# A change to a kernel

A Trainium2 kernel in raw Bass. Each change is traced through the code before it is run; then its result is given, and at the end why.

## The inputs

The reference program's inputs, by name, type and shape:

~~~text
x: float32 [12500, 128]
src: int32 [412500]
dst: int32 [412500]
edge_attr_64: float32 [412500, 64]
L0_gnn_W_in: float32 [128, 128]
L0_gnn_b_in: float32 [128]
L0_gnn_W_out: float32 [128, 128]
L0_gnn_b_out: float32 [128]
L0_gnn_w_ih: float32 [384, 256]
L0_gnn_w_hh: float32 [384, 128]
L0_gnn_b_ih: float32 [384]
L0_gnn_b_hh: float32 [384]
L1_gnn_W1: float32 [320, 128]
L1_gnn_b1: float32 [128]
L1_gnn_W2: float32 [128, 128]
L1_gnn_b2: float32 [128]
L1_gnn_Wa: float32 [64, 1]
L1_gnn_ba: float32 [1]
~~~

## The kernel

This version passes the check below. Parts that the changes do not touch are left out, as marked.

~~~python
import concourse.bass as bass
from concourse import mybir
import numpy as np
F32 = mybir.dt.float32
I32 = mybir.dt.int32
BF16 = mybir.dt.bfloat16
ALU = mybir.AluOpType
ACT = mybir.ActivationFunctionType
AXX = mybir.AxisListType.X
P = 128
N, D, E, BOND = 12500, 128, 412500, 64
NB = -(-N // P)
# ... lines 13 to 15 left out
BK = HU * HV
TP = 125
TT = E // TP
assert TP * TT == E and BK >= NB
RING = 16
# ... lines 21 to 24 left out
assert SLOTS >= (E + NB * (P - 1)) // P
SG = 27
SCOLS = P * SG
assert SCOLS >= SLOTS + RING
HS = SLOTS // 2
SIDE = HS * P
A_TURNS, B_TURNS = 112, 110
S_TURNS = A_TURNS + B_TURNS
assert A_TURNS * RING >= (SIDE + NB * (P - 1)) // P
assert B_TURNS * RING >= (E - SIDE + 2 * NB * (P - 1)) // P
SG_S = A_TURNS * RING // P
S_COLS = 2 * P * SG_S
assert S_COLS >= S_TURNS * RING + RING
QW = 4
QUADROWS = QW * P
QPS = 5
QSTEPS = HS // HALF
QSIDE = QSTEPS // 2 * QPS
assert QSIDE >= (SIDE + NB * (QUADROWS - 1)) // QUADROWS
assert QSIDE >= (E - SIDE + NB * (P - 1) + NB * (QUADROWS - 1)) // QUADROWS
SG_Q = 5
Q_COLS = QSIDE + P * SG_Q
assert P * SG_Q >= QSIDE + QPS
MIX = 16
assert MIX >= HALF + QPS and (QSTEPS + 1) * MIX <= S_COLS
HC, CG = 110, 5
HSTEPS = TT // HC
assert HSTEPS * HC == TT and HSTEPS % 2 == 0 and HC % CG == 0 and CG * HU <= P
PT = 10
PIECES = 3 * D
XW = PIECES // 2
IDS = BOND
XS = IDS + 2
REC = XS + D + 1
WIN = REC - BOND
SRC_NONE, DST_NONE = NB * P, 16000
# ... lines 61 to 66 stand in the diff
CROWS = 110
RINGW = 8800
class Chain:
    def __init__(self, engine, sem):
        self.engine, self.sem, self.base, self.turn, self.per, self.n = engine, sem, 0, 0, 0, 0
    def loop(self, turn, per):
        self.turn, self.per, self.n = turn, per, 0
    def end(self, turns):
        assert self.n == self.per, (self.n, self.per)
        self.base += turns * self.per
        self.turn, self.per, self.n = 0, 0, 0
    def mark(self, instruction):
        instruction.then_inc(self.sem, 1)
        self.n += 1
        if self.per == 0:
            self.base += 1
            self.n = 0
            return self.base
        return self.n
    def wait(self, mark=None):
        if self.per == 0:
            self.engine.wait_ge(self.sem, self.base if mark is None else mark)
        else:
            mark = self.n if mark is None else mark
            self.engine.wait_ge(self.sem, self.turn * self.per + (self.base + mark))
    def link(self, instruction):
        self.mark(instruction)
        self.wait()
class Core:
    def __init__(self, nc, ins, out):
        self.nc, self.ins, self.out = nc, ins, out
        def sb(name, shape, dt=F32):
            return nc.alloc_sbuf_tensor(name, shape, dt)
        self.consts = sb("consts", [P, 3 * P + SG + SG_S + SG_Q])
        self.iota = self.consts[:, 0:P]
        self.ident = self.consts[:, P:2 * P]
# ... lines 103 to 106 left out
        self.before = sb("before", [P, P], BF16)
        self.after = sb("after", [P, P], BF16)
        self.ident_b = sb("ident_b", [P, P], BF16)
        self.ones = sb("ones", [P, P], BF16)
        self.ones_f = sb("ones_f", [P, P])
# ... lines 112 to 115 left out
        self.p3_b = self.p3_flat.bitcast(BF16).rearrange("p (b d) -> p b d", d=PIECES)
        self.acc = sb("acc", [P, NB + 1, D + 1])
        self.acc_flat = self.acc[:, :, :].rearrange("p a b -> p (a b)")
        self.ring = sb("ring", [P, RINGW])
# ... lines 120 to 129 left out
        self.sum_out = self.p3_flat[:, 0:(NB + 1) * (D + 1)].rearrange("p (b d) -> p b d", d=D + 1)
        self.spare = self.p3_flat[:, (NB + 1) * (D + 1):(NB + 1) * XW]
        self.bank = [nc.alloc_psum_tensor(f"bank{n}", [P, 512], F32) for n in range(8)]
        self.iota_p = self.bank[7][:, 0:P]
        def dram(name, shape, dt=F32):
            return nc.dram_tensor(name, shape, dt).ap()
# ... lines 136 to 138 left out
        self.x_pad = dram("x_padded", [NPAD, D])
# ... lines 140 to 151 left out
    def part(self, first, words):
        return self.ring[:, first:first + words]
    def sem(self, name):
        self.stage_sems.append(self.nc.alloc_semaphore(name))
        return self.stage_sems[-1]
    def sems(self, name, n):
        return [self.sem(f"{name}{k}") for k in range(n)]
    def weight(self, n, width=D, part=P):
        return self.w[0:part, n * D:n * D + width]
W_IN, W_OUT, W_IH1, W_IH2, W_HH, W_1A, W_1B, W_2, W_1C, W_A = 0, 1, 2, 5, 8, 11, 12, 13, 14, 15
B_IH, B_HH, B_1 = 0, 3, 6
def load_constants_and_count(c):
    nc, ins = c.nc, c.ins
# ... lines 165 to 167 left out
    s_flag, s_cs, s_step, s_viol = c.sem("flag_sum"), c.sem("counts_copied"), c.sem("count_steps"), c.sem("violations")
# ... lines 169 to 173 left out
    after = scratch[:, 7000:7000 + TT // 2].bitcast(BF16)
# ... lines 175 to 189 left out
    with nc.Block() as block:
        @block.sync
        def _(sp):
            sp.dma_start(raw[:, 0, 0:TT], ins["src"].rearrange("(p t) -> p t", p=TP)).then_inc(s_ids, 16)
            sp.dma_start(raw[:, 1, 0:TT], ins["dst"].rearrange("(p t) -> p t", p=TP)).then_inc(s_ids, 16)
            sp.wait_ge(s_fill, 1)
            with nc.allow_non_contiguous_dma(reason="one id per partition"):
                sp.dma_start(raw[0:TP - 1, 1, TT:TT + 1],
                             ins["dst"].rearrange("(p t) -> p t", p=TP)[1:TP, 0:1]).then_inc(s_edge, 16)
            sp.wait_ge(s_pads, 1)
            sp.dma_start(c.ids_d[E:E + P, :], pad_ids).then_inc(s_out, 16)
            for edges in c.edges:
                sp.dma_start(edges[SIDE:SIDE + QUADROWS, :].rearrange("(p k) r -> p k r", k=QW),
                             blank.unsqueeze(1).to_broadcast([P, QW, REC])).then_inc(s_out, 16)
            sp.dma_start(c.bond_d[E:E + P, :], blank_x[:, 0:BOND]).then_inc(s_out, 16)
            sp.dma_start(c.x_pad[N:NPAD, :], blank_x[0:NPAD - N, :]).then_inc(s_out, 16)
# ... lines 206 to 296 left out
def make_slot_tables(c, jobs, label):
    nc = c.nc
    s_in, s_step, s_made, s_out = (c.sem(label + "_counts_in"), c.sem(label + "_steps"), c.sem(label + "_made"),
# ... lines 300 to 304 left out
    upto, zero, rest = c.part(0, BK), c.part(128, BK), c.part(256, BK)
    with nc.Block() as block:
# ... lines 307 to 321 left out
        def _(dve):
            step = Chain(dve, s_step)
            step.link(nc.vector.memset(zero, 0.0))
            for k, (row, slotno, tables, col, limit, shift_by) in enumerate(jobs):
# ... lines 326 to 329 left out
                nodes = c.part(512, sg).bitcast(BF16)[:, 0:sg]
# ... lines 331 to 357 left out
def sort_by_dst(c):
    nc = c.nc
    s_step, s_h, s_rank, s_pos = c.sem("sort_steps"), c.sem("sort_hot"), c.sem("sort_ranks"), c.sem("sort_positions")
    s_run, s_go, s_bond = c.sem("sort_run_in"), c.sem("sort_go"), c.sem("sort_bonds_in")
# ... lines 362 to 439 left out
    s_in, s_hi, s_rem, s_mid, s_low, s_zero = (c.sem("x_in"), c.sem("x_high"), c.sem("x_rest"), c.sem("x_mid"),
                                               c.sem("x_low"), c.sem("x_zero"))
# ... lines 442 to 485 left out
def sum_in_first(c):
    nc = c.nc
    s_tab, s_ready, s_zero, s_step, s_go = (c.sem("p_tables"), c.sem("p_iota"), c.sem("p_zeroed"), c.sem("p_steps"),
                                            c.sem("p_go"))
# ... lines 490 to 493 left out
    PAIRS, BANKS, W = RING // 2, 4, D + 1
    gath = c.part(0, RING * W).rearrange("p (k r) -> p k r", k=RING)
    top = RING * W
# ... lines 497 to 630 left out
def sort_records(c):
    nc = c.nc
    s_tab, s_run, s_first, s_step = c.sem("r_tables"), c.sem("r_run_in"), c.sem("r_first"), c.sem("r_steps")
    s_ids, s_bond, s_sc = c.sems("r_ids_in", RING), c.sems("r_bonds_in", RING), c.sems("r_scattered", RING)
    s_idf, s_hot, s_t, s_tc = c.sem("r_ids_read"), c.sem("r_hot"), c.sem("r_turned"), c.sem("r_turned_copied")
    s_rank, s_read, s_x, s_xv, s_pos, s_go = (c.sem("r_ranks"), c.sem("r_ranks_read"), c.sem("r_x_done"),
                                              c.sem("r_x_copied"), c.sem("r_positions"), c.sem("r_go"))
    QUADS, BK1 = RING // QUAD, NB + 1
    rec = c.part(0, RING * REC).rearrange("p (k r) -> p k r", k=RING)
    top = RING * REC
# ... lines 641 to 659 left out
    turned = [c.bank[1 + n][:, 0:QUAD * P // 2].bitcast(BF16).rearrange("p (k b) -> p k b", k=QUAD) for n in range(2)]
    found = [c.bank[3 + n][:, :].rearrange("p (k d) -> p k d", k=QUAD) for n in range(2)]
    with nc.Block() as block:
# ... lines 663 to 696 left out
        def _(dve):
# ... lines 698 to 719 left out
            def place(i, q):
                g, ks = q // 2, slice(QUAD * q, QUAD * (q + 1))
                dve.wait_ge(s_rank, i * QUADS + (q + 1))
                for j in range(QUAD):
                    nc.vector.tensor_tensor_reduce(
                        junk[:, j, :], ranks[:, j, :], hist[g][:, QUAD * q % HALF + j, :], 1.0, 0.0, ALU.mult, ALU.add,
                        posf[:, q, j:j + 1]).then_inc(s_read, 1)
                for k in range(QUAD * q, QUAD * (q + 1)):
                    dve.wait_ge(s_sc[k], 16 * i)
                dve.wait_ge(s_read, i * RING + QUAD * (q + 1))
                nc.vector.tensor_copy(pos[:, ks], posf[:, q, :]).then_inc(s_pos, 1)
# ... lines 731 to 739 left out
        def _(pe):
# ... lines 741 to 743 left out
            def count(weights, j, q):
                hot_src = hist[q // 2][:, QUAD * q % HALF + j, :]
                return nc.tensor.matmul(ranks[:, j, :], weights[:, :], hot_src, start=False, stop=False,
                                        skip_group_check=True)
# ... lines 748 to 823 left out
def sum_rest(c):
    nc = c.nc
    s_zero, s_step, s_go = c.sem("s_zeroed"), c.sem("s_steps"), c.sem("s_go")
# ... lines 827 to 830 left out
    PAIRS, IN_BANKS, W = RING // 2, 2, D + 1
    GROUPS = ((0, 3), (3, QPS))
    gath = c.part(0, RING * W).rearrange("p (k r) -> p k r", k=RING)
    top = RING * W
# ... lines 835 to 845 left out
    with nc.Block() as block:
        @block.sync
        def _(sp):
            def load_ids(u, g):
                starts = slot_values(c, mybir.EngineType.SP, D_STARTS, u * HALF + HS, HALF)
                sp.wait_ge(s_idx, u + 1)
                for k, start in zip(range(g * HALF, (g + 1) * HALF), starts):
                    sp.dma_start(ids[:, k, :], c.ids_d[bass.ds(start, P), :]).then_inc(s_ids[g], 16)
# ... lines 854 to 872 left out
        def _(dve):
            step = Chain(dve, s_step)
            nc.vector.memset(gath[:, :, D:W], 1.0).then_inc(s_zero, 1)
            nc.vector.memset(c.sum_out, 0.0).then_inc(s_zero, 1)
            dve.wait_ge(s_zero, 2)
            def prepare_in(i, g, ahead=0):
                a, b = g * HALF, (g + 1) * HALF
                dve.wait_ge(s_ids[g], i * (16 * HALF) + 16 * HALF * (ahead + 1))
# ... lines 881 to 883 left out
                step.wait()
                nc.vector.tensor_tensor(hot_in[:, a:b, :], lo_in.unsqueeze(2).to_broadcast([P, HALF, P]),
                                        c.iota_p.unsqueeze(1).to_broadcast([P, HALF, P]), ALU.is_equal).then_inc(s_hot_in, 1)
            def prepare_out(i, g, h, ahead=0):
                a, b = GROUPS[h]
                lo = lo_out[:, a * QW:b * QW]
                dve.wait_ge(s_win[2 * g + h], i * (16 * (b - a)) + 16 * (b - a) * (ahead + 1))
# ... lines 891 to 897 left out
            def add_in(u, r, blocks):
                dve.wait_ge(s_agg_in, u * (PAIRS // 2) + (PAIRS + r + 1))
                for k in range(2 * r, 2 * r + 2):
                    to = c.acc[:, bass.ds(blocks[k], 1), :].rearrange("p o d -> p (o d)")
                    dve.wait_ge(s_acc_in, u * HALF + (k + 2 * IN_BANKS))
                    nc.vector.tensor_tensor(to, in_bank[r % IN_BANKS][:, k % 2 * W:(k % 2 + 1) * W], to,
                                            ALU.add).then_inc(s_acc_in, 1)
            def add_out(u, j, blocks):
                dve.wait_ge(s_agg_out, u * QPS + (2 * QPS + j + 1))
                to = c.sum_out[:, bass.ds(blocks[HALF + j], 1), :].rearrange("p o d -> p (o d)")
                dve.wait_ge(s_acc_out, u * QPS + (j + QPS))
                nc.vector.tensor_tensor(to, out_bank[j], to, ALU.add).then_inc(s_acc_out, 1)
# ... lines 910 to 933 left out
        def _(pool):
            pool.wait_ge(s_zero, 2)
            with pool.Fori(0, HS // RING) as i:
                for g in range(2):
                    pool.wait_ge(s_idx, i * 2 + (g + 3))
                    pool.wait_ge(s_agg_in, i * PAIRS + PAIRS // 2 * (g + 1))
                    pool.sem_inc(s_go, 1)
                    for k in range(g * HALF, (g + 1) * HALF):
                        pool.indirect_dma_start(
                            out=gath[:, k, 0:D], out_offset=None, in_=c.ins["x"],
# ... lines 944 to 946 left out
        def _(pe):
            pe.sem_inc(s_idx, 2)
            pe.sem_inc(s_agg_in, PAIRS)
            pe.sem_inc(s_agg_out, 2 * QPS)
            pe.sem_inc(s_acc_in, 2 * IN_BANKS)
            pe.sem_inc(s_acc_out, QPS)
            pe.wait_ge(s_zero, 2)
            def sum_out(u, g, j):
                for h, (a, b) in enumerate(GROUPS):
                    if j == a:
                        pe.wait_ge(s_hot_out, u * 2 + (h + 1))
                pe.wait_ge(s_acc_out, u * QPS + (j + 1))
                for k in range(QW):
                    last = nc.tensor.matmul(out_bank[j], hot_out[:, j * QW + k, :], win[:, g * QPS + j, k, 2:2 + W],
                                            start=(k == 0), stop=(k == QW - 1))
                last.then_inc(s_agg_out, 1)
            def sum_in(i, g, r):
                u = 2 * i + g
                if r == 0:
                    pe.wait_ge(s_hot_in, u + 1)
                pe.wait_ge(s_acc_in, u * HALF + (2 * r + 2))
                for k in range(2 * r, 2 * r + 2):
                    pe.wait_ge(s_g[g * HALF + k], 16 * i + 16)
                    last = nc.tensor.matmul(in_bank[r % IN_BANKS][:, k % 2 * W:(k % 2 + 1) * W], hot_in[:, g * HALF + k, :],
                                            gath[:, g * HALF + k, :], start=True, stop=True)
                last.then_inc(s_agg_in, 1)
            with pe.Fori(0, QSTEPS // 2) as i:
                for g in range(2):
                    u = 2 * i + g
                    sum_out(u, g, 0)
                    sum_in(i, g, 0)
                    sum_out(u, g, 1)
                    sum_out(u, g, 2)
                    sum_in(i, g, 1)
                    sum_out(u, g, 3)
                    sum_in(i, g, 2)
                    sum_out(u, g, 4)
                    sum_in(i, g, 3)
# ... lines 985 to 1037 stand in the diff
            step = Chain(dve, s_step)
# ... lines 1039 to 1130 stand in the diff
            nc.tensor.matmul(c.bank[2][:, 0:3 * D], col_in, c.weight(W_IH1, 3 * D), start=True, stop=False,
                             skip_group_check=True)
            nc.tensor.matmul(c.bank[2][:, 0:3 * D], col_out, c.weight(W_IH2, 3 * D), start=False, stop=False,
                             skip_group_check=True)
            nc.tensor.matmul(c.bank[2][:, 0:2 * D], third, row(B_HH, 2 * D), start=False, stop=False,
                             skip_group_check=True)
# ... lines 1137 to 1218 stand in the diff
                for n in range(2):
                    b = 2 * i + n
# ... lines 1221 to 1227 stand in the diff
                pool.wait_ge(s_hout[n], 8 * NB)
                pool.wait_ge(s_qout[n], 8 * NB)
def messages(c):
    nc = c.nc
    s_zero, s_step, s_go = c.sem("m_zeroed"), c.sem("m_steps"), c.sem("m_go")
    s_ld, s_g = c.sems("m_loaded", RING), c.sems("m_gathered", RING)
    s_idx, s_hot, s_t, s_tc, s_x = c.sem("m_index"), c.sem("m_onehot"), c.sem("m_transposed"), c.sem("m_t_copied"), c.sem("m_pre_done")
    s_pre, s_w, s_msg, s_agg, s_acc = c.sem("m_pre_added"), c.sem("m_weights"), c.sem("m_msg"), c.sem("m_sum_done"), c.sem("m_added")
    EW = BOND + 2
    top = RING * EW
    edge = c.part(0, top).rearrange("p (k r) -> p k r", k=RING)
    gath = c.part(top, RING * (D + 1)).rearrange("p (k d) -> p k d", d=D + 1)
    top += RING * (D + 1)
    msg = c.part(top, RING * (D + 1)).rearrange("p (k d) -> p k d", d=D + 1)
    top += RING * (D + 1)
    onehot = c.part(top, RING * P).rearrange("p (k d) -> p k d", d=P)
    top += RING * P
    hot_t = [c.part(top + n * (QUAD * P // 2), QUAD * P // 2).bitcast(BF16) for n in range(2)]
    top += QUAD * P
    bond_t = [c.part(top + n * QUAD * P, QUAD * P)[0:BOND, :] for n in range(2)]
    assert top + 2 * QUAD * P <= RINGW
    lo = [c.small[:, 16 + 8 * g:24 + 8 * g] for g in range(2)]
    gidx = [c.small[:, 64 + 8 * g:72 + 8 * g].bitcast(I32) for g in range(2)]
    t_bank, b_bank, x_bank, sums = c.bank[0:2], c.bank[2:4], c.bank[4:6], c.bank[6:8]
    PAIRS, QUADS = RING // 2, RING // QUAD
    with nc.Block() as block:
        @block.sync
        def _(sp):
            for edges, first, last in ((c.edges[0], 0, A_TURNS), (c.edges[1], A_TURNS, S_TURNS + 1)):
                with sp.Fori(first, last) as i:
                    for g in range(2):
                        starts = slot_values(c, mybir.EngineType.SP, S_STARTS, i * RING + g * HALF, HALF)
                        for k, start in zip(range(g * HALF, (g + 1) * HALF), starts):
                            if k % QUAD == 0:
                                sp.wait_ge(s_t, i * QUADS + (k // QUAD + 1))
                            sp.dma_start(edge[:, k, :], edges[bass.ds(start, P), 0:EW]).then_inc(s_ld[k], 16)
        def find(dve, step, i, g):
# ... lines 1265 to 1268 left out
            step.link(nc.vector.tensor_tensor(lo[g], edge[:, a:b, IDS], c.blk_s[:, bass.ds(i * RING + a, HALF)],
                                              ALU.subtract))
# ... lines 1271 to 1275 left out
        def _(dve):
            step = Chain(dve, s_step)
            nc.vector.memset(c.acc[:, :, :], 0.0).then_inc(s_zero, 1)
            nc.vector.memset(gath[:, :, D:D + 1], 0.0).then_inc(s_zero, 1)
            nc.vector.memset(c.p3[:, NB, :], 0.0).then_inc(s_zero, 1)
            dve.wait_ge(s_zero, 3)
# ... lines 1282 to 1285 left out
            def add_gathered(i, q):
# ... lines 1287 to 1289 left out
                for h in range(2):
                    rows = gath[:, QUAD * q + 2 * h:QUAD * q + 2 * h + 2, :]
                    x = x_bank[h][:, 0:2 * (D + 1)].rearrange("p (k d) -> p k d", k=2)
                    nc.vector.tensor_tensor(rows[:, :, 0:D], x[:, :, 0:D], rows[:, :, 0:D], ALU.add).then_inc(s_pre, 1)
                    nc.vector.tensor_copy(rows[:, :, D], x[:, :, D]).then_inc(s_pre, 1)
            add_gathered(0, 0)
            with dve.Fori(0, S_TURNS) as i:
                step.loop(i, 2)
                def add_sums(q):
                    for r in range(2 * q, 2 * q + 2):
                        dve.wait_ge(s_agg, i * PAIRS + (r + 1))
                        for j in range(2):
                            k = 2 * r + j
                            dst = c.acc[:, bass.ds(blocks[k % HALF], 1), :].rearrange("p o d -> p (o d)")
                            nc.vector.tensor_tensor(dst, sums[r % 2][:, j * (D + 1):(j + 1) * (D + 1)], dst,
                                                    ALU.add).then_inc(s_acc, 1)
# ... lines 1306 to 1324 left out
        def _(pool):
            pool.wait_ge(s_zero, 3)
            def gather(i, q):
# ... lines 1328 to 1331 left out
                pool.sem_inc(s_go, 1)
# ... lines 1333 to 1342 left out
        def _(pe):
            pe.sem_inc(s_t, QUADS)
            pe.sem_inc(s_msg, RING)
            pe.sem_inc(s_acc, 4)
            pe.sem_inc(s_pre, 4)
            pe.wait_ge(s_zero, 3)
            def transposes(i, q, first=False):
                pe.wait_ge(s_hot, i * RING + QUAD * (q + 1))
                if not first:
                    pe.wait_ge(s_tc, i * (2 * QUADS) + 2 * (q - 1))
                for j in range(QUAD):
                    pe.wait_ge(s_ld[QUAD * q + j], 16 * i + 16)
                for j in range(QUAD):
                    nc.tensor.transpose(t_bank[q % 2][:, j * P:(j + 1) * P], onehot[:, QUAD * q + j, :], c.ident)
                for j in range(QUAD):
                    last = nc.tensor.transpose(b_bank[q % 2][0:BOND, j * P:(j + 1) * P],
                                               edge[:, QUAD * q + j, 0:BOND], c.ident)
                last.then_inc(s_t, 1)
            def products(i, q):
                blocks = slot_values(c, mybir.EngineType.PE, S_BLOCKS, i * RING + QUAD * q, QUAD)
                pe.wait_ge(s_tc, i * (2 * QUADS) + 2 * (q + 1))
                for j in range(QUAD):
                    if j % 2 == 0:
                        pe.wait_ge(s_pre, i * (4 * QUADS) + (4 * q + j + 2))
                    out = x_bank[j // 2][:, (j % 2) * (D + 1):(j % 2 + 1) * (D + 1)]
                    bond, hot = bond_t[q % 2][:, j * P:(j + 1) * P], hot_t[q % 2][:, j * P:(j + 1) * P]
                    nc.tensor.matmul(out, bond, c.weight(W_1C, D + 1, BOND), start=True, stop=False,
                                     skip_group_check=True)
                    p = c.p3_b[:, bass.ds(blocks[j], 1), :].rearrange("p o d -> p (o d)")
                    nc.tensor.matmul(out[:, 0:D], hot, p[:, 0:D], start=False, stop=False, skip_group_check=True)
                    nc.tensor.matmul(out[:, 0:D], hot, p[:, D:2 * D], start=False, stop=False,
                                     skip_group_check=True)
                    last = nc.tensor.matmul(out[:, 0:D], hot,
p[:, 2 * D:3 * D],
                                            start=False, stop=True, skip_group_check=True)
                last.then_inc(s_x, 1)
# ... lines 1379 to 1397 left out
        def _(act):
# ... lines 1399 to 1406 left out
            with act.Fori(0, S_TURNS) as i:
                def message(q):
# ... lines 1409 to 1411 left out
                    nc.scalar.activation(weights, gath[:, QUAD * q:QUAD * (q + 1), D], ACT.Sigmoid,
                                         bias=c.ba[:, :]).then_inc(s_w, 1)
                    act.wait_ge(s_w, i * QUADS + (q + 1))
                    for j in range(QUAD):
                        k = QUAD * q + j
                        nc.scalar.activation(msg[:, k, 0:D], gath[:, k, 0:D], ACT.Relu,
                                             scale=msg[:, k, D:D + 1]).then_inc(s_msg, 1)
# ... lines 1419 to 1421 left out
def finish(c):
    nc = c.nc
    s_go = c.sem("go5")
    s_step, s_in, s_t, s_tc, s_y2, s_y, s_var, s_std = (c.sem("f_steps"), c.sems("f_in", 2), c.sem("f_t"), c.sem("f_tc"),
                                                       c.sem("f_prod"), c.sem("f_y"), c.sem("f_var"), c.sem("f_std"))
    s_sum = c.sem("f_sums")
    msg, o = c.part(2064, RING * (D + 1)).rearrange("p (k d) -> p k d", d=D + 1), c.part(4128, 2048)
    nodes = c.p3[:, :, 0:D]
    sums = [msg[:, 6 + n, 0:D] for n in range(2)]
# ... lines 1431 to 1433 left out
    t1 = msg[:, 5, 0:D]
    turned, product = c.bank[0:2], c.bank[2:4]
    mv = o[:, 0:2 * NB].rearrange("p (b k) -> p b k", k=2)
    rstd = o[:, 256:256 + NB]
    st, st2 = o[:, 400:406], o[:, 416:418]
# ... lines 1439 to 1455 left out
            def transpose(b, n):
                pe.wait_ge(s_sum, b + 1)
                pe.wait_ge(s_tc, b + 1)
                nc.tensor.transpose(turned[n][:, 0:P], sums[n], c.ident).then_inc(s_t, 1)
# ... lines 1460 to 1519 left out
def kernel(x, src, dst, edge_attr_64, L0_gnn_W_in, L0_gnn_b_in, L0_gnn_W_out, L0_gnn_b_out, L0_gnn_w_ih,
# ... lines 1521 to 1539 left out
    given, ins = {}, {}
    for name, array in arrays.items():
        given[f"in_{name}"] = np.ascontiguousarray(array)
        ins[name] = nc.dram_tensor(f"in_{name}", array.shape, mybir.dt.from_np(array.dtype), kind="ExternalInput").ap()
# ... lines 1544 to 1546 left out
~~~

## The check

Each version is built for the chip and then run in the instruction-level simulator with its race detector on. The run must end, and the outputs must be finite and agree with the reference within bounds. A version can fail by a data race, a semaphore race, a deadlock, NaN or inf, wrong values, a read of memory that it has not written, or a refusal by the build. The simulator fills memory that was never written with NaN and refuses most reads of bytes that still belong to an earlier tile.

## Change 1, to the kernel above

~~~diff
--- before.py
+++ after.py
@@ -61,6 +61,8 @@
 COPIES = 5
 SPARTS = 4
 assert TURNS % SPARTS == 0
+XSLOTS = 7
+assert NB % (2 * XSLOTS) == 0
 XPARTS = 7
 XB = NB // XPARTS
 assert XB * XPARTS == NB
@@ -985,53 +987,70 @@
 def node_update(c):
     nc, ins = c.nc, c.ins
     s_go, s_tab = c.sem("go3"), c.sem("n_tables")
-    s_in, s_step, s_m, s_t, s_tc = c.sems("n_in", 2), c.sem("n_steps"), c.sem("n_means"), c.sem("n_transposed"), c.sem("n_copied")
+    s_in, s_step, s_t, s_tc = c.sems("n_in", XSLOTS), c.sem("n_steps"), c.sem("n_transposed"), c.sem("n_copied")
     s_zero, s_col, s_fold, s_folded = c.sem("n_zeroed"), c.sem("n_bias_in"), c.sem("n_folds"), c.sem("n_folds_copied")
+    s_bias, s_biases, s_rc, s_mean = c.sem("n_bias_pieces"), c.sems("n_bias_rows", 3), c.sem("n_counts"), c.sem("n_means")
     s_gate, s_sig, s_pre, s_tanh = c.sem("n_gates"), c.sem("n_sig"), c.sem("n_pre"), c.sem("n_tanh")
     s_y, s_var, s_std, s_h, s_ht, s_htc = c.sem("n_y"), c.sem("n_var"), c.sem("n_std"), c.sem("n_h"), c.sem("n_ht"), c.sem("n_htc")
-    s_pq, s_pc, s_qc, s_hout, s_qout = c.sem("n_pq"), c.sem("n_p_copied"), c.sem("n_q_copied"), c.sems("n_h_out", 2), c.sems("n_q_out", 2)
-    s_split = c.sem("n_split")
-    g, m, o = c.part(0, 2064), c.part(2064, RING * (D + 1)), c.part(4128, 2048)
-    msg = m.rearrange("p (k d) -> p k d", d=D + 1)
+    s_pq, s_high, s_q, s_rem, s_mid, s_low = (c.sem("n_pq"), c.sem("n_p_high"), c.sem("n_q_copied"), c.sem("n_p_rest"),
+                                              c.sem("n_p_mid"), c.sem("n_p_low"))
+    s_hout, s_qout = c.sems("n_h_out", 2), c.sems("n_q_out", 2)
     W = D + 1
-    node_sum = c.sum_out
+    top = [0]
+    def place(words, part=P, dt=F32):
+        top[0] += words
+        return c.part(top[0] - words, words)[0:part, :].bitcast(dt)
+    xs = [place(D) for _ in range(XSLOTS)]
+    m_in, m_out = ([place(D) for _ in range(2)] for _ in range(2))
+    m_t = [place(3 * P) for _ in range(2)]
+    has_t = [place(P // 2, 9, BF16) for _ in range(2)]
+    rz = [place(2 * D) for _ in range(2)]
+    t1, t2, t3, keep, drop = (place(D) for _ in range(5))
+    col_in, col_out = place(D), place(D)
+    third = place(P, 1)
+    bias, rest = place(4 * D, 3), place(4 * D, 3)
+    rows9 = place(2 * D, 9, BF16)
+    piece = [place(2 * D, 3, BF16) for _ in range(2)]
+    b1_rest, b1_rows = place(D, 1), place(D // 2, 3, BF16)
+    b1_piece = [place(D // 2, 1, BF16) for _ in range(2)]
+    has = place((NB + 1) * 9 // 2 + 1, P, BF16)[:, 0:(NB + 1) * 9].rearrange("p (b c k) -> p b c k", c=3, k=3)
+    rc_in, rc_out = place(NB + 1), place(NB + 1)
+    mv = place(2 * (NB + 1)).rearrange("p (b k) -> p b k", k=2)
+    rstd = place(NB + 1)
+    st, st2 = place(6), place(2)
+    h1, hT, q, rem = ([place(D) for _ in range(2)] for _ in range(4))
+    assert top[0] <= RINGW
     nodes = c.acc[:, :, 0:D]
-    mx = [g[:, 2 * W + 256 * n:2 * W + 256 * (n + 1)] for n in range(2)]
-    m_out = [g[:, 2 * W + 512 + D * n:2 * W + 512 + D * (n + 1)] for n in range(2)]
-    m_t = [g[:, 2 * W + 768 + 4 * P * n:2 * W + 768 + 4 * P * (n + 1)] for n in range(2)]
-    xs = [m[:, D * n:D * (n + 1)] for n in range(2)]
-    rz = [m[:, 2 * D * (n + 1):2 * D * (n + 2)] for n in range(2)]
-    t1, t2, t3, col_in, col_out = (m[:, D * n:D * (n + 1)] for n in range(6, 11))
-    mv = o[:, 0:2 * (NB + 1)].rearrange("p (b k) -> p b k", k=2)
-    rstd = o[:, 256:256 + NB + 1]
-    st, st2 = o[:, 400:406], o[:, 416:418]
-    rcs = [o[:, 424 + 2 * n:426 + 2 * n] for n in range(2)]
-    h1 = [msg[:, n, 0:D] for n in range(2)]
-    hT = [msg[:, 2 + n, 0:D] for n in range(2)]
-    bias, third = o[:, 512:1024], o[0:1, 1024:1024 + P]
-    q = [msg[:, 4 + n, 0:D] for n in range(2)]
-    pf, rem = msg[:, 10, 0:D], msg[:, 11, 0:D]
-    gates, cand = c.bank[2:4], c.bank[4:6]
-    one = c.ones_f[0:1, 0:P]
+    turned, gates, cand = c.bank[0:2], c.bank[2:4], c.bank[4:6]
     row = lambda n, width=D: c.rows[0:1, n * D:n * D + width]
+    flat = lambda ap: ap.rearrange("p o d -> p (o d)")
+    TURN, TURNS_N = 2 * XSLOTS, NB // (2 * XSLOTS)
     with nc.Block() as block:
         @block.sync
         def _(sp):
+            sp.wait_ge(s_zero, 4)
+            with nc.allow_non_contiguous_dma(reason="one value per partition"):
+                sp.dma_start(col_in[:, 0:1], ins["b_in"]).then_inc(s_col, 16)
+                sp.dma_start(col_out[:, 1:2], ins["b_out"]).then_inc(s_col, 16)
+            for n in range(XSLOTS):
+                sp.dma_start(xs[n], c.x_pad[n * P:(n + 1) * P, :]).then_inc(s_in[n], 16)
             sp.dma_start(c.tab[S_STARTS:S_STARTS + 1, :], c.s_tables[0]).then_inc(s_tab, 16)
             sp.dma_start(c.tab[S_BLOCKS:S_BLOCKS + 1, :], c.s_tables[1]).then_inc(s_tab, 16)
             sp.dma_start(c.blk_s[:, :], c.s_tables[2].to_broadcast([P, S_COLS])).then_inc(s_tab, 16)
-            sp.wait_ge(s_zero, 6)
-            with nc.allow_non_contiguous_dma(reason="one value per partition"):
-                sp.dma_start(col_in[:, 0:1], ins["b_in"]).then_inc(s_col, 16)
-                sp.dma_start(col_out[:, 1:2], ins["b_out"]).then_inc(s_col, 16)
-            def load(b, n):
+            for k, at in ((1, 0), (2, 1), (3, 2)):
+                sp.wait_ge(s_bias, 2 * k)
+                source, b1_source = ((piece[0], b1_piece[0]), (piece[1], b1_piece[1]), (piece[0], b1_piece[0]))[at]
+                sp.dma_start(rows9[3 * at:3 * at + 3, :], source).then_inc(s_biases[at], 16)
+                sp.dma_start(b1_rows[at:at + 1, :], b1_source).then_inc(s_biases[at], 16)
+            def reload(i, j):
+                b = i * TURN + j
                 sp.wait_ge(s_y, b + 1)
-                sp.dma_start(xs[n], c.x_pad[bass.ds(b * P, P), :]).then_inc(s_in[n], 16)
-            with sp.Fori(0, NB // 2) as i:
-                for n in range(2):
-                    load(2 * i + n, n)
-            sp.wait_ge(s_y, NB + 1)
-            sp.dma_start(xs[0], c.x_pad[0:P, :]).then_inc(s_in[0], 16)
+                sp.dma_start(xs[j % XSLOTS], c.x_pad[bass.ds((b + XSLOTS) * P, P), :]).then_inc(s_in[j % XSLOTS], 16)
+            with sp.Fori(0, TURNS_N - 1) as i:
+                for j in range(TURN):
+                    reload(i, j)
+            for j in range(XSLOTS):
+                reload(TURNS_N - 1, j)
             sp.wait_ge(s_tab, 48)
         @block.vector
         def _(dve):
@@ -1039,92 +1058,91 @@
             nc.vector.memset(col_in, 0.0).then_inc(s_zero, 1)
             nc.vector.memset(col_out, 0.0).then_inc(s_zero, 1)
             nc.vector.memset(third, 0.0).then_inc(s_zero, 1)
-            for n in range(2):
-                nc.vector.memset(mx[n], 0.0).then_inc(s_zero, 1)
+            dve.wait_ge(s_zero, 3)
+            nc.vector.memset(third[:, 2:3], 1.0).then_inc(s_zero, 1)
+            nc.vector.memset(has, 1.0).then_inc(s_zero, 1)
+            step.mark(nc.vector.tensor_scalar(rc_in, c.acc[:, :, D], 1.0, None, ALU.max))
+            step.mark(nc.vector.tensor_scalar(rc_out, c.sum_out[:, :, D], 1.0, None, ALU.max))
             dve.wait_ge(s_zero, 5)
-            nc.vector.memset(third[:, 2:3], 1.0).then_inc(s_zero, 1)
-            for n in range(2):
-                nc.vector.memset(mx[n][:, D + 2:D + 3], 1.0).then_inc(s_zero, 1)
-            dve.wait_ge(s_zero, 8)
+            for k, sums in enumerate((c.acc, c.sum_out)):
+                nc.vector.tensor_scalar(has[:, :, :, k], sums[:, :, D:W].to_broadcast([P, NB + 1, 3]), 1.0, None,
+                                        ALU.min).then_inc(s_rc, 1)
+            step.wait()
+            nc.vector.reciprocal(rc_in, rc_in).then_inc(s_rc, 1)
+            nc.vector.reciprocal(rc_out, rc_out).then_inc(s_rc, 1)
             dve.wait_ge(s_fold, 1)
             nc.vector.tensor_copy(c.weight(W_IH1, 3 * D), c.bank[0][:, 0:3 * D]).then_inc(s_folded, 1)
             nc.vector.tensor_copy(c.weight(W_IH2, 3 * D), c.bank[1][:, 0:3 * D]).then_inc(s_folded, 1)
-            nc.vector.tensor_copy(bias[:, 0:3 * D], c.bank[2][:, 0:3 * D]).then_inc(s_folded, 1)
-            nc.vector.tensor_copy(bias[:, 3 * D:4 * D], c.bank[3][:, 0:D]).then_inc(s_folded, 1)
-            def means(b, n, turn):
-                into = c.acc[:, bass.ds(b, 1), :].rearrange("p o d -> p (o d)")
-                out = node_sum[:, bass.ds(b, 1), :].rearrange("p o d -> p (o d)")
-                rc = rcs[n]
-                dve.wait_ge(s_in[n], 16 * turn + 16)
-                dve.wait_ge(s_t, b + 1)
+            step.mark(nc.vector.tensor_copy(bias[:, 0:3 * D], c.bank[2][0:3, 0:3 * D]))
+            step.link(nc.vector.tensor_copy(bias[:, 3 * D:4 * D], c.bank[3][0:3, 0:D]))
+            nc.vector.tensor_copy(piece[0], bias).then_inc(s_bias, 1)
+            nc.vector.tensor_copy(b1_piece[0], row(B_1)).then_inc(s_bias, 1)
+            dve.wait_ge(s_bias, 2)
+            step.mark(nc.vector.tensor_tensor(rest, bias, piece[0], ALU.subtract))
+            step.link(nc.vector.tensor_tensor(b1_rest, row(B_1), b1_piece[0], ALU.subtract))
+            nc.vector.tensor_copy(piece[1], rest).then_inc(s_bias, 1)
+            nc.vector.tensor_copy(b1_piece[1], b1_rest).then_inc(s_bias, 1)
+            dve.wait_ge(s_bias, 4)
+            dve.wait_ge(s_biases[0], 32)
+            nc.vector.tensor_tensor(piece[0], rest, piece[1], ALU.subtract).then_inc(s_bias, 1)
+            nc.vector.tensor_tensor(b1_piece[0], b1_rest, b1_piece[1], ALU.subtract).then_inc(s_bias, 1)
+            def gru(i, j):
+                n, b, x = j % 2, i * TURN + j, xs[j % XSLOTS]
+                y = flat(nodes[:, bass.ds(b, 1), :])
+                dve.wait_ge(s_sig, b + 1)
+                step.link(nc.vector.tensor_tensor(t1, cand[n][:, 0:D], rz[n][:, 0:D], ALU.mult))
+                nc.vector.tensor_tensor(t2, gates[n][:, 2 * D:3 * D], t1, ALU.add).then_inc(s_pre, 1)
+                step.mark(nc.vector.scalar_tensor_tensor(keep, rz[n][:, D:2 * D], 1.0, x, ALU.add, ALU.mult))
+                dve.wait_ge(s_tanh, b + 1)
+                step.link(nc.vector.scalar_tensor_tensor(drop, rz[n][:, D:2 * D], 1.0, t3, ALU.subtract, ALU.mult))
+                nc.vector.tensor_tensor(y, keep, drop, ALU.subtract).then_inc(s_y, 1)
+                dve.wait_ge(s_y, b + 1)
                 dve.sem_inc(s_go, 1)
-                step.mark(nc.vector.tensor_scalar(rc[:, 0:1], into[:, D:D + 1], 1.0, None, ALU.max))
-                step.link(nc.vector.tensor_scalar(rc[:, 1:2], out[:, D:D + 1], 1.0, None, ALU.max))
-                step.link(nc.vector.reciprocal(rc, rc))
-                nc.vector.tensor_scalar(mx[n][:, 0:W], into, rc[:, 0:1], None, ALU.mult).then_inc(s_m, 1)
-                nc.vector.tensor_scalar(m_out[n], out[:, 0:D], rc[:, 1:2], None, ALU.mult).then_inc(s_m, 1)
-                nc.vector.tensor_scalar(mx[n][:, W:W + 1], out[:, D:D + 1], rc[:, 1:2], None, ALU.mult).then_inc(s_m, 1)
-            means(0, 0, 0)
-            with dve.Fori(0, NB // 2) as i:
-                step.loop(i, 18)
-                for n in range(2):
-                    b = 2 * i + n
-                    means(b + 1, 1 - n, i + n)
-                    x = xs[n]
-                    y = nodes[:, bass.ds(b, 1), :].rearrange("p o d -> p (o d)")
-                    dve.wait_ge(s_sig, b + 1)
-                    step.link(nc.vector.tensor_tensor(t1, cand[n][:, 0:D], rz[n][:, 0:D], ALU.mult))
-                    nc.vector.tensor_tensor(t2, gates[n][:, 2 * D:3 * D], t1, ALU.add).then_inc(s_pre, 1)
-                    dve.wait_ge(s_tanh, b + 1)
-                    step.link(nc.vector.tensor_tensor(t1, x, t3, ALU.subtract))
-                    step.link(nc.vector.tensor_tensor(t1, t1, rz[n][:, D:2 * D], ALU.mult))
-                    step.link(nc.vector.tensor_tensor(t1, t1, t3, ALU.add))
-                    nc.vector.tensor_tensor(y, x, t1, ALU.add).then_inc(s_y, 1)
-                    dve.wait_ge(s_y, b + 3)
-                    dve.sem_inc(s_go, 1)
-                    step.link(nc.vector.bn_stats(st, y))
-                    dve.sem_inc(s_go, 1)
-                    step.link(nc.vector.bn_aggr(st2, st))
-                    nc.vector.tensor_copy(mv[:, bass.ds(b, 1), :].rearrange("p o k -> p (o k)"), st2).then_inc(s_var, 1)
-                    dve.wait_ge(s_var, b + 1)
-            step.end(NB // 2)
-            dve.wait_ge(s_t, NB + 3)
+                step.link(nc.vector.bn_stats(st, y))
+                dve.sem_inc(s_go, 1)
+                step.link(nc.vector.bn_aggr(st2, st))
+                nc.vector.tensor_copy(flat(mv[:, bass.ds(b, 1), :]), st2).then_inc(s_var, 1)
+            with dve.Fori(0, TURNS_N - 1) as i:
+                step.loop(i, 5 * TURN)
+                for j in range(TURN):
+                    gru(i, j)
+            step.end(TURNS_N - 1)
+            for j in range(TURN):
+                gru(TURNS_N - 1, j)
+            dve.wait_ge(s_var, NB)
             nc.vector.memset(mv[:, NB, :], 0.0).then_inc(s_var, 1)
             dve.wait_ge(s_var, NB + 1)
             nc.vector.tensor_scalar(rstd, mv[:, :, 1], 1e-5, None, ALU.add).then_inc(s_var, 1)
             dve.wait_ge(s_std, 1)
             step.link(nc.vector.reciprocal(rstd, rstd))
             def normalise(b, n, turn):
-                y = nodes[:, bass.ds(b, 1), :].rearrange("p o d -> p (o d)")
                 if not isinstance(turn, int):
                     dve.wait_ge(s_hout[n], 16 * turn)
-                dve.wait_ge(s_ht, b + 1)
-                dve.sem_inc(s_go, 1)
-                nc.vector.tensor_scalar(h1[n], y, mv[:, bass.ds(b, 1), 0], rstd[:, bass.ds(b, 1)],
-                                        ALU.subtract, ALU.mult).then_inc(s_h, 1)
-            normalise(0, 0, 0)
-            with dve.Fori(0, NB // 2) as i:
-                step.loop(i, 6)
+                    dve.wait_ge(s_ht, b - 1)
+                nc.vector.tensor_scalar(h1[n], flat(nodes[:, bass.ds(b, 1), :]), mv[:, bass.ds(b, 1), 0],
+                                        rstd[:, bass.ds(b, 1)], ALU.subtract, ALU.mult).then_inc(s_h, 1)
+            def split(b, n):
+                parts = flat(c.p3_b[:, bass.ds(b, 1), :])
+                dve.wait_ge(s_high, b + 1)
+                nc.vector.tensor_tensor(rem[n], c.bank[2 + n][:, 0:D], parts[:, 0:D], ALU.subtract).then_inc(s_rem, 1)
+            def lowest(b, n):
+                parts = flat(c.p3_b[:, bass.ds(b, 1), :])
+                dve.wait_ge(s_mid, b + 1)
+                nc.vector.tensor_tensor(parts[:, 2 * D:3 * D], rem[n], parts[:, D:2 * D], ALU.subtract).then_inc(s_low, 1)
+            for n in range(2):
+                normalise(n, n, 0)
+            with dve.Fori(0, NB // 2 - 1) as i:
                 for n in range(2):
-                    b = 2 * i + n
-                    normalise(b + 1, 1 - n, i + n)
-                    dve.wait_ge(s_qout[n], 16 * i)
-                    dve.wait_ge(s_pq, b + 3)
-                    dve.wait_ge(s_pc, b + 3)
-                    nc.vector.tensor_copy(q[n], c.bank[2 + n][:, D:2 * D]).then_inc(s_qc, 1)
-                    parts = c.p3_b[:, bass.ds(b, 1), :].rearrange("p o d -> p (o d)")
-                    step.link(nc.vector.tensor_copy(parts[:, 0:D], pf))
-                    step.link(nc.vector.tensor_tensor(rem, pf, parts[:, 0:D], ALU.subtract))
-                    step.link(nc.vector.tensor_copy(parts[:, D:2 * D], rem))
-                    nc.vector.tensor_tensor(parts[:, 2 * D:3 * D], rem, parts[:, D:2 * D], ALU.subtract).then_inc(s_split, 1)
-                    dve.wait_ge(s_split, b + 1)
-            step.end(NB // 2)
+                    split(2 * i + n, n)
+                    normalise(2 * i + (n + 2), n, i + 1)
+                    lowest(2 * i + n, n)
+            for n in range(2):
+                split(NB - 2 + n, n)
+                lowest(NB - 2 + n, n)
+            dve.wait_ge(s_low, NB)
         @block.tensor
         def _(pe):
-            pe.sem_inc(s_m, 6)
-            for ring in (s_t, s_tc, s_gate, s_pre, s_y):
-                pe.sem_inc(ring, 2)
-            pe.wait_ge(s_zero, 8)
+            pe.wait_ge(s_zero, 4)
             pe.wait_ge(s_col, 32)
             nc.tensor.matmul(c.bank[0][:, 0:3 * D], c.weight(W_IN), c.weight(W_IH1, 3 * D), start=True, stop=True)
             nc.tensor.matmul(c.bank[1][:, 0:3 * D], c.weight(W_OUT), c.weight(W_IH2, 3 * D), start=True, stop=True)
@@ -1137,82 +1155,134 @@
             nc.tensor.matmul(c.bank[2][:, 0:3 * D], third, row(B_IH, 3 * D), start=False, stop=True,
                              skip_group_check=True)
             nc.tensor.matmul(c.bank[3][:, 0:D], third, row(B_HH + 2), start=True, stop=True).then_inc(s_fold, 1)
-            def transposes(b, n):
-                pe.wait_ge(s_m, 3 * b + (3 + 6))
-                pe.wait_ge(s_tc, b + 1)
-                nc.tensor.transpose(c.bank[n][:, 0:P], mx[n][:, 0:D], c.ident)
-                nc.tensor.transpose(c.bank[n][:, P:2 * P], m_out[n], c.ident)
-                nc.tensor.transpose(c.bank[n][:, 2 * P:3 * P], mx[n][:, D:2 * D], c.ident)
-                nc.tensor.transpose(c.bank[n][:, 3 * P:4 * P], xs[n], c.ident).then_inc(s_t, 1)
-            pe.wait_ge(s_folded, 4)
+            def transposes(i, j):
+                n, b = j % 2, i * TURN + j
+                pe.wait_ge(s_mean, 2 * b + 2)
+                pe.wait_ge(s_in[j % XSLOTS], i * 32 + 16 * (j // XSLOTS + 1))
+                pe.wait_ge(s_tc, 2 * b + 2)
+                nc.tensor.transpose(turned[n][:, 0:P], m_in[n], c.ident)
+                nc.tensor.transpose(turned[n][:, P:2 * P], m_out[n], c.ident)
+                nc.tensor.transpose(turned[n][:, 2 * P:3 * P], xs[j % XSLOTS], c.ident)
+                nc.tensor.matmul(turned[n][0:9, 3 * P:4 * P], has[:, bass.ds(b, 1), :, :].rearrange("p o c k -> p (o c k)"),
+                                 c.ident_b[:, :], start=True, stop=True).then_inc(s_t, 1)
+            pe.sem_inc(s_tc, 4)
+            pe.sem_inc(s_pre, 2)
+            pe.wait_ge(s_folded, 2)
+            pe.wait_ge(s_bias, 2)
+            pe.wait_ge(s_rc, 4)
             transposes(0, 0)
-            with pe.Fori(0, NB // 2) as i:
-                for n in range(2):
-                    b = 2 * i + n
-                    pe.wait_ge(s_pre, b + 1)
-                    pe.wait_ge(s_tc, b + 3)
-                    in_t, out_t, has_t, x_t = (m_t[n][:, k * P:(k + 1) * P] for k in range(4))
-                    nc.tensor.matmul(gates[n][:, 0:3 * D], in_t, c.weight(W_IH1, 3 * D), start=True, stop=False,
-                                     skip_group_check=True)
-                    nc.tensor.matmul(gates[n][:, 0:3 * D], out_t, c.weight(W_IH2, 3 * D), start=False, stop=False,
-                                     skip_group_check=True)
-                    nc.tensor.matmul(gates[n][:, 0:2 * D], x_t, c.weight(W_HH, 2 * D), start=False, stop=False,
-                                     skip_group_check=True)
-                    nc.tensor.matmul(gates[n][:, 0:3 * D], has_t, bias[:, 0:3 * D], start=False, stop=True,
-                                     skip_group_check=True)
-                    nc.tensor.matmul(cand[n][:, 0:D], x_t, c.weight(W_HH + 2), start=True, stop=False)
-                    nc.tensor.matmul(cand[n][:, 0:D], has_t, bias[:, 3 * D:4 * D], start=False, stop=True).then_inc(s_gate, 1)
-                    transposes(b + 1, 1 - n)
-            pe.wait_ge(s_tc, NB + 3)
-            for ring in (s_ht, s_htc, s_pq, s_pc, s_qc):
-                pe.sem_inc(ring, 2)
+            for at in range(3):
+                pe.wait_ge(s_biases[at], 32)
+            def gate(i, j):
+                n, b = j % 2, i * TURN + j
+                pe.wait_ge(s_pre, b + 1)
+                pe.wait_ge(s_tc, 2 * b + 6)
+                in_t, out_t, x_t = (m_t[n][:, k * P:(k + 1) * P] for k in range(3))
+                nc.tensor.matmul(gates[n][:, 0:3 * D], in_t, c.weight(W_IH1, 3 * D), start=True, stop=False,
+                                 skip_group_check=True)
+                nc.tensor.matmul(gates[n][:, 0:3 * D], out_t, c.weight(W_IH2, 3 * D), start=False, stop=False,
+                                 skip_group_check=True)
+                nc.tensor.matmul(gates[n][:, 0:2 * D], x_t, c.weight(W_HH, 2 * D), start=False, stop=False,
+                                 skip_group_check=True)
+                nc.tensor.matmul(gates[n][:, 0:3 * D], has_t[n], rows9[:, 0:3 * D], start=False, stop=True,
+                                 skip_group_check=True)
+                nc.tensor.matmul(cand[n][:, 0:D], x_t, c.weight(W_HH + 2), start=True, stop=False)
+                nc.tensor.matmul(cand[n][:, 0:D], has_t[n], rows9[:, 3 * D:4 * D], start=False,
+                                 stop=True).then_inc(s_gate, 1)
+            with pe.Fori(0, TURNS_N - 1) as i:
+                for j in range(TURN):
+                    transposes(i + (j + 1) // TURN, (j + 1) % TURN)
+                    gate(i, j)
+            for j in range(TURN):
+                if j + 1 < TURN:
+                    transposes(TURNS_N - 1, j + 1)
+                gate(TURNS_N - 1, j)
+            pe.sem_inc(s_htc, 2)
             def transpose(b, n):
                 pe.wait_ge(s_h, b + 1)
                 pe.wait_ge(s_htc, b + 1)
-                nc.tensor.transpose(c.bank[n][:, 0:P], h1[n], c.ident).then_inc(s_ht, 1)
+                nc.tensor.transpose(turned[n][:, 0:P], h1[n], c.ident).then_inc(s_ht, 1)
+            def products(b, n):
+                pe.wait_ge(s_htc, b + 3)
+                if not isinstance(b, int) or b > 1:
+                    pe.wait_ge(s_rem, b - 1)
+                    pe.wait_ge(s_q, b - 1)
+                nc.tensor.matmul(c.bank[2 + n][:, 0:2 * D], hT[n], c.weight(W_1A, 2 * D), start=True, stop=False,
+                                 skip_group_check=True)
+                nc.tensor.matmul(c.bank[2 + n][:, 0:D], c.ones[0:3, :], b1_rows, start=False, stop=True,
+                                 skip_group_check=True).then_inc(s_pq, 1)
             transpose(0, 0)
-            with pe.Fori(0, NB // 2) as i:
+            for n in range(2):
+                transpose(n + 1, 1 - n)
+                products(n, n)
+            with pe.Fori(1, NB // 2 - 1) as i:
                 for n in range(2):
-                    b = 2 * i + n
-                    pq = c.bank[2 + n]
-                    pe.wait_ge(s_qc, b + 1)
-                    pe.wait_ge(s_pc, b + 1)
-                    pe.wait_ge(s_htc, b + 3)
-                    nc.tensor.matmul(pq[:, 0:D], hT[n], c.weight(W_1A), start=True, stop=False)
-                    nc.tensor.matmul(pq[:, 0:D], one, row(B_1), start=False, stop=True)
-                    nc.tensor.matmul(pq[:, D:2 * D], hT[n], c.weight(W_1B), start=True, stop=True).then_inc(s_pq, 1)
-                    transpose(b + 1, 1 - n)
+                    transpose(2 * i + (n + 1), 1 - n)
+                    products(2 * i + n, n)
+            transpose(NB - 1, 1)
+            for n in range(2):
+                products(NB - 2 + n, n)
         @block.scalar
         def _(act):
+            def scale(b, n):
+                act.wait_ge(s_t, b + 1)
+                for to, sums, rc in ((m_in[n], c.acc, rc_in), (m_out[n], c.sum_out, rc_out)):
+                    nc.scalar.activation(to, flat(sums[:, bass.ds(b, 1), 0:D]), ACT.Copy,
+                                         scale=rc[:, bass.ds(b, 1)]).then_inc(s_mean, 1)
             def copy(b, n):
+                act.wait_ge(s_t, b + 3)
                 act.wait_ge(s_gate, b + 1)
-                act.wait_ge(s_t, b + 3)
-                nc.scalar.copy(m_t[n], c.bank[n][:, 0:4 * P]).then_inc(s_tc, 1)
+                nc.scalar.copy(m_t[n], turned[n][:, 0:3 * P]).then_inc(s_tc, 1)
+                nc.scalar.copy(has_t[n], turned[n][0:9, 3 * P:4 * P]).then_inc(s_tc, 1)
+            act.sem_inc(s_t, 2)
+            act.sem_inc(s_gate, 2)
+            act.wait_ge(s_rc, 4)
+            for n in range(2):
+                scale(n, n)
             copy(0, 0)
-            with act.Fori(0, NB // 2) as i:
-                for n in range(2):
-                    b = 2 * i + n
-                    act.wait_ge(s_gate, b + 3)
-                    act.wait_ge(s_y, b + 1)
-                    nc.scalar.activation(rz[n], gates[n][:, 0:2 * D], ACT.Sigmoid).then_inc(s_sig, 1)
+            def gate(i, j, ahead):
+                n, b = j % 2, i * TURN + j
+                if ahead > 0:
                     copy(b + 1, 1 - n)
-                    act.wait_ge(s_pre, b + 3)
-                    act.wait_ge(s_y, b + 2)
-                    nc.scalar.activation(t3, t2, ACT.Tanh).then_inc(s_tanh, 1)
+                if ahead > 1:
+                    scale(b + 2, n)
+                act.wait_ge(s_gate, b + 3)
+                nc.scalar.activation(rz[n], gates[n][:, 0:2 * D], ACT.Sigmoid).then_inc(s_sig, 1)
+                act.wait_ge(s_pre, b + 3)
+                nc.scalar.activation(t3, t2, ACT.Tanh).then_inc(s_tanh, 1)
+            with act.Fori(0, TURNS_N - 1) as i:
+                for j in range(TURN):
+                    gate(i, j, 2)
+            for j in range(TURN):
+                gate(TURNS_N - 1, j, TURN - 1 - j)
             act.wait_ge(s_var, NB + 2)
             nc.scalar.activation(rstd, rstd, ACT.Sqrt).then_inc(s_std, 1)
             def copy_h(b, n):
+                act.wait_ge(s_ht, b + 1)
+                if not isinstance(b, int) or b > 1:
+                    act.wait_ge(s_pq, b - 1)
+                nc.scalar.copy(hT[n], turned[n][:, 0:P]).then_inc(s_htc, 1)
+            def pieces(i, n):
+                b = 2 * i + n
+                parts = flat(c.p3_b[:, bass.ds(b, 1), :])
                 act.wait_ge(s_pq, b + 1)
-                act.wait_ge(s_ht, b + 3)
-                nc.scalar.copy(hT[n], c.bank[n][:, 0:P]).then_inc(s_htc, 1)
+                nc.scalar.copy(parts[:, 0:D], c.bank[2 + n][:, 0:D]).then_inc(s_high, 1)
+                if not isinstance(i, int) or i:
+                    act.wait_ge(s_qout[n], 16 * i)
+                nc.scalar.copy(q[n], c.bank[2 + n][:, D:2 * D]).then_inc(s_q, 1)
+                act.wait_ge(s_rem, b + 1)
+                nc.scalar.copy(parts[:, D:2 * D], rem[n]).then_inc(s_mid, 1)
             copy_h(0, 0)
-            with act.Fori(0, NB // 2) as i:
+            for n in range(2):
+                copy_h(n + 1, 1 - n)
+                pieces(0, n)
+            with act.Fori(1, NB // 2 - 1) as i:
                 for n in range(2):
-                    b = 2 * i + n
-                    act.wait_ge(s_pq, b + 3)
-                    act.wait_ge(s_split, b)
-                    nc.scalar.copy(pf, c.bank[2 + n][:, 0:D]).then_inc(s_pc, 1)
-                    copy_h(b + 1, 1 - n)
+                    copy_h(2 * i + (n + 1), 1 - n)
+                    pieces(i, n)
+            copy_h(NB - 1, 1)
+            for n in range(2):
+                pieces(NB // 2 - 1, n)
         @block.gpsimd
         def _(pool):
             with pool.Fori(0, NB // 2) as i:
@@ -1221,7 +1291,7 @@
                     pool.wait_ge(s_h, b + 1)
                     pool.sem_inc(s_go, 1)
                     pool.dma_start(c.h_dram[bass.ds(b * P, P), :], h1[n]).then_inc(s_hout[n], 16)
-                    pool.wait_ge(s_qc, b + 3)
+                    pool.wait_ge(s_q, b + 1)
                     pool.sem_inc(s_go, 1)
                     pool.dma_start(c.q_dram[bass.ds(b * P, P), :], q[n]).then_inc(s_qout[n], 16)
             for n in range(2):
~~~

### Trace

1. Hunks in order.
- Constants: `XSLOTS = 7`; NB = 98, `TURN` = 14, `TURNS_N` = 7.
- Head and SP: the ring is re-carved by `place`; new semaphores; seven `xs` slots on `s_in[0..6]`; bias pieces go by DMA into `rows9` and `b1_rows` on `s_biases`.
- DVE: `has`, `rc_in`, `rc_out`, bf16 bias split, new `gru` (5 marks), then `normalise`, `split` (reads `bank[2 + n]`), `lowest`.
- PE and ACT: `transposes` into banks 0/1, `gate` into banks 2 to 5, `products` into banks 2/3; ACT gains `scale`, a two-part `copy`, and `pieces`.
- Pool: the q store waits on `s_q, b + 1`.

2. Ring space in words: xs 896, means 512, `m_t` 768, `has_t` 128, `rz` 512, five temporaries 640, columns 256, `third` 128, `bias`/`rest` 1024, `rows9` 256, `piece` 512, b1 buffers 320, `has` 446, rc 198, `mv` 198, `rstd` 99, stats 8, last eight buffers 1024. The total is 7925 words, 31700 bytes of 35200, so `top[0] <= RINGW` holds.

3. Setup. `has` is set to 1.0, and slots k = 0, 1 are rewritten after `s_zero, 5`. `has_t` row 3c + k meets `rows9` row `3 * at + k`; rows 0, 1, 2 of bank 2 come from `col_in` column 0, `col_out` column 1 and `third` column 2, so the pairing agrees. Is `piece[0]` overwritten under its DMA? `dve.wait_ge(s_biases[0], 32)` precedes the rewrite, and SP's third pass waits `s_bias` 6. Banks 0/1 are freed by `s_folded, 2`, banks 2/3 by `s_bias, 2`, which follows the `step.link` on the bias copies. The writers of `c.ident_b` and `c.ones` are left out. Whether ACT `Copy` takes a register-offset `scale`, and whether a stationary operand may have a register offset, the Trainium skill does not say.

4. First-phase counts, with pre-increments `s_tc` 4, `s_pre` 2, `s_t` 2, `s_gate` 2.
- `transposes` b: `s_tc` 2b + 2 means copies through b − 2 are done. b = 0 needs 2, b = 50 needs 102 = 4 + 2·49, b = 97 needs 196.
- `s_in`: b = 7 (i = 0, j = 7) needs 32; b = 14 needs 48, the third load of slot 0; b = 97 needs 192 + 32 = 224, the 14th load of slot 6. The last `reload` is b = 90, loading block 97.
- `gate` b: `s_tc` 2b + 6 is copy b, 200 at b = 97; `s_pre` b + 1 frees the banks of b − 2.
- Cycle test: PE's `transposes` b + 1 needs `scale` b + 1, issued in ACT's `gate` b − 1 behind `copy` b, which needs only transposes b and PE gate b − 2. Every wait points backwards.

5. Removed waits. `act.wait_ge(s_y, ...)` is gone: can sigmoid b overwrite `rz[n]` while `drop` b − 2 reads it? ACT has already passed `s_pre, b + 2` for tanh b − 1, and that increment was issued after `dve.wait_ge(s_y, b - 1)` of block b − 2; closed. `t3` is covered the same way by `s_pre, b + 3`. `t2` is rewritten only after `s_tanh` of the previous block. The in-loop `s_var` wait is gone: `bn_aggr` b + 1 rewrites `st2`, read by the `mv` copy of b, with several linked DVE instructions between them but no wait naming `s_var`. That rests on the strict FIFO of the VectorE queue and is a minor doubt. The marks per block are t1, keep, drop, stats, aggr, five, matching `5 * TURN`.

6. Arithmetic: `keep - drop` = (z + 1)x − (z − 1)n = x + zx + (1 − z)n, equal to the old x + (x − n)z + n. `min(count, 1)` equals count / max(count, 1) for whole counts. `W_1A`, `W_1B` are 11 and 12, so the 2D-wide product fills both halves; the second matmul adds where the first set the bits.

7. Second-phase counts. `normalise` b waits `s_ht` b − 1 and `s_hout[n]`; the last in-loop call is 2·47 + 3 = 97. `products` b waits `s_htc` b + 3, and `s_rem`, `s_q` at b − 1, so both readers of block b − 2 have left the bank: at b = 2 both need 1, at b = 97 both need 96. `q[n]` is guarded by `s_qout[n], 16 * i`. Start-up: `split` 0 needs `s_high` 1, from `pieces(0, 0)`, from `products(0, 0)`, which needs only `normalise` 0 and 1. `copy_h(2)` needs `normalise` 2, issued after `split` 0 and needing the pool's first h store. No cycle forms. `rem[n]` is rewritten by `split` b + 2 after `lowest` b passed `s_mid`; the read by `lowest` b itself is again a same-engine matter.

8. Readers of `bank[2 + n]` inside one block. ACT, b = 0:
`nc.scalar.copy(parts[:, 0:D], c.bank[2 + n][:, 0:D]).then_inc(s_high, 1)`, then directly
`nc.scalar.copy(q[n], c.bank[2 + n][:, D:2 * D]).then_inc(s_q, 1)`.
DVE: `dve.wait_ge(s_high, b + 1)`, then `tensor_tensor(rem[n], c.bank[2 + n][:, 0:D], ...)`.
Is the DVE read ordered against ACT's q read? `split` waits only on `s_high`, never on `s_q`. ACT's `act.wait_ge(s_rem, b + 1)` stands after the q copy, not before it. For i > 0 the extra `s_qout[n]` wait concerns the store of b − 2 and says nothing about `split` b. Both reads cover all 128 partitions and use bank 2 (b = 0, 50, 96) or bank 3 (b = 1, 97). The Trainium skill, "PSUM — Partial Sum Buffer", states that two engines on one bank and quadrant collide, a ScalarE read with a VectorE read included, also at disjoint columns, and that readers then mostly get wrong data. The old code kept this pair apart with `dve.wait_ge(s_pc, b + 3)` ahead of DVE's q copy; that wait left with the hunk. In the first phase the like pair stays ordered, since DVE reads `gates[n]` only after `s_sig`. The second-phase pair is an unordered bank conflict.

9. Weighing. Space, counts, liveness and values hold on the printed lines. The open points of step 3 could stop the build earlier, but nothing printed shows that. The `st2` and `rem` doubts are possible only and would fall in the same class. The missing order of step 8 exists on every schedule and in all 98 blocks, first at b = 0 in bank 2. The forecast is a data race in the form of a PSUM bank conflict between ACT's q copy and DVE's `split`.

Verdict before the run: it fails with a data race (chance of passing: 14 in 100).

### Result

The version failed with a data race.

~~~text
PsumBankConflict: PSUM bank conflict (core 0): DVE READ(bank2) and the earlier Activation READ(bank2) both use PSUM bank 2, partitions 0-31, and nothing orders them: the earlier instruction is Activation instruction #3120 and engine DVE is only synchronized with Activation instructions through #3119.
Prior Instruction I-9081 : ACT TensorCopy out=[dt.float32@ring_set+7413:[[8800, 128], [1, 128]]] in=[dt.float32@bank2_set+128:[[512, 128], [1, 128]]]  update:S[n_q_copied]++1
Current Instruction I-7581 : DVE TensorTensor out=[dt.float32@ring_set+7669:[[8800, 128], [1, 128]]] in=[dt.float32@bank2_set:[[512, 128], [1, 128]], dt.bfloat16@p3_set:R[DVE_tmp_7586][[38016, 128], [1, 128]]] op=AluOpType.subtract  update:S[n_p_rest]++1
~~~

## Trying a fix

Step 8 found this: Activation #3120, I-9081, is the q copy from bank 2 that raises `n_q_copied`; DVE's I-7581 is `split`, synchronized only through #3119, the `s_high` copy. `split` must also wait for `s_q`, which leaves ACT's own order untouched.

~~~diff
--- before.py
+++ after.py
@@ -1125,4 +1125,5 @@
                 parts = flat(c.p3_b[:, bass.ds(b, 1), :])
                 dve.wait_ge(s_high, b + 1)
+                dve.wait_ge(s_q, b + 1)
                 nc.vector.tensor_tensor(rem[n], c.bank[2 + n][:, 0:D], parts[:, 0:D], ALU.subtract).then_inc(s_rem, 1)
             def lowest(b, n):
~~~

The count `b + 1` on `s_q` covers q copy b, so both ACT reads of the bank end before `split` b, and `products` b + 2 already waits for all readers. The new risk is a cycle: q copy b may wait for q store b - 2, which needs only q copy b - 2 and h blocks already normalised, so none closes. A second-phase fault hidden behind the first stop, or in `messages`, remains possible. Chance of passing: 84 in 100.

The patched version passed the check.

The pass confirms that the missing order between the q copy and `split` was the fault; the patched version was not run on a chip. This is a cure, not a quieter check. It gives up the overlap of the two reads, and from `i` = 1 on `split` b also waits for q store b - 2 through `s_qout[n]`. Moving `act.wait_ge(s_rem, b + 1)` ahead of the q copy, in place of the added wait, would order the pair without that second wait (not run).

## Why change 1 failed

The rule is that of the Trainium skill, "PSUM — Partial Sum Buffer": two engines may not use one bank and quadrant at once, and neither disjoint columns nor read against read is an exception. In the passing kernel ACT read the bank first, and `dve.wait_ge(s_pc, b + 3)` held DVE's q copy behind it. By the same page a chip would be harmed where the reads overlap: status 1004 and mostly wrong read data (not run).

The trace in hindsight. Step 8 decided it and holds: it named the exact pair, the bank and the lost `s_pc` wait.

The run reached the simulator, so the build doubts of step 3 (register-offset `scale`, register-offset stationary `has`) are settled. The `st2` doubt of step 5 and the `rem[n]` doubt of step 7 stand in instructions that the patched version leaves alone, and it passed; this settles them for the checker, not for the chip. Step 3 left open the writers of `c.ident_b` and `c.ones`, which are left out; the pass raised nothing against them. The message shows bank 2, so n = 0; b = 0 is likely, since the block is not named.

To carry over. When a change lets two engines use one PSUM bank, list every access of that bank, reads and writes alike, and check that each pair of different engines on one quadrant is ordered, by one wait or by a chain of waits; disjoint columns and read against read give no protection.
